# A change to a kernel

A Trainium2 kernel in raw Bass. Each change is traced through the code before it is run; then its result is given, and at the end why.

## The inputs

From the reference program:

~~~python
kernel_name = 'mk_vit_tower_d2_tok_img256_r4_a0c09e'
~~~

The reference program's inputs, by name, type and shape:

~~~text
x: float32 [8, 3, 128, 128]
L0_tok_Wp: float32 [768, 64]
L0_tok_bp: float32 [64]
L0_tok_W1: float32 [2, 64]
L0_tok_b1: float32 [64]
L0_tok_W2: float32 [64, 64]
L0_tok_b2: float32 [64]
L0_attn_Wq: float32 [512, 64]
L0_attn_Wk: float32 [64, 64]
L0_attn_Wv: float32 [64, 64]
L0_attn_Wo: float32 [64, 512]
L0_ffn_attention_mask: float32 [8, 1, 1, 1024]
L0_ffn_wr: float32 [64, 1]
L0_ffn_br: float32 [1]
L0_ffn_w1: float32 [64, 256]
L0_ffn_b1: float32 [256]
L0_ffn_w2: float32 [256, 64]
L0_ffn_b2: float32 [64]
L1_attn_edge_index: int32 [2, 16384]
L1_attn_edge_attr: float32 [16384, 3]
L1_attn_Wq: float32 [64, 64]
L1_attn_bq: float32 [64]
L1_attn_Wk: float32 [64, 64]
L1_attn_bk: float32 [64]
L1_attn_Wv: float32 [64, 64]
L1_attn_bv: float32 [64]
L1_attn_Wo: float32 [64, 64]
L1_attn_bo: float32 [64]
L1_attn_We: float32 [3, 8]
L1_attn_be: float32 [8]
L1_ffn_router_w: float32 [8, 64]
L1_ffn_w1: float32 [8, 64, 64]
L1_ffn_b1: float32 [8, 64]
L1_ffn_w2: float32 [8, 64, 64]
L1_ffn_b2: float32 [8, 64]
~~~

## The kernel

This version passes the check below. Parts that the changes do not touch are left out, as marked.

~~~python
import numpy as np
import concourse.bass as bass
from concourse import mybir
from contextlib import ExitStack
P = 128
BATCH, CH, SIDE, PATCH = 8, 3, 128, 16
NP = SIDE // PATCH
TOK = NP * NP
D = 64
HEADS = 8
HD = D // HEADS
EXPERTS = 8
HID = 4 * D
KX = CH * PATCH * PATCH // P
SC0 = 1.0 / float(np.sqrt(np.float32(8)))
SC0_INV = float(np.nextafter(np.float32(1) / np.float32(SC0), np.float32(4)))
FIELDS = {
    "wp": [("Wp", P, KX * D)],
    "pos": [("posW2", D + 2, D), ("posW1", 3, D), ("grid", 3, P)],
    "ident": [("ident", P, P)],
    "attn0": [("Wq0", P, 4 * D), ("Wk0", P, D), ("WoT", P, 4 * D), ("col_idx", P, 1), ("row_pow", P, 2)],
    "both": [("WvT", D, 2 * D), ("w1f", D, HID), ("wr", D, 1), ("Wq1", D, 2 * P), ("Wk1", D, 2 * P), ("Wv1", D, D)],
# ... lines 23 to 29 left out
TWICE = ("both",)
def width(group):
    return sum(n for _, _, n in FIELDS[group])
def vit_tower(nc, I, packs, out):
# ... lines 34 to 37 left out
    ALU = mybir.AluOpType
    ACT = mybir.ActivationFunctionType
    X = mybir.AxisListType.X
    NT = BATCH * TOK
    SLOTS = NT // P
    HALF = NT // 2
    EDGES = I["L1_attn_edge_index"].shape[1]
    ROWE = EDGES // P
    KSEL = max(1, TOK // 2) - 1
    EPS = 1e-5
    WARM = 12
    EXPO = 127
    ABSENT = D * EXPO
    ctx = ExitStack()
    with ctx:
        def sb(name, shape, dt=fp32):
            return ctx.enter_context(nc.sbuf_tensor(name, shape, dt))
        def sem(name):
            return ctx.enter_context(nc.semaphore(name))
        pack = {g: sb(f"pack_{g}", [P, width(g)]) for g in FIELDS}
        at = {}
# ... lines 59 to 72 left out
        WqP = at["Wq1"].rearrange("d (g n) -> d g n", g=2)
        WkP = at["Wk1"].rearrange("d (g n) -> d g n", g=2)
        Wv1, Wo1, bv_rep, bo_rep, WeB, bq1, bk1 = (at[n] for n in ("Wv1", "Wo1", "bv_rep", "bo_rep", "We", "bq1", "bk1"))
# ... lines 76 to 91 left out
        bq_scaled = sb("bq_scaled", [P, 2])
        G = sb("G", [P, HEADS, D])
# ... lines 94 to 110 left out
        xC = [sb(f"xC{i}", [P, HALF]) for i in range(3)]
# ... lines 112 to 132 left out
        WoS = sb("WoS", [P, SLOTS, HEADS, D])
        hid = sb("hid", [P, 2, NT])
        wdiag = sb("wdiag", [P, 4, TOK])
        wcol = sb("wcol", [P, 4])
        equal_h = sb("equal_h", [P, 4, TOK], bf16)
        tie_h = sb("tie_h", [P, 4, TOK], bf16)
        qT1 = sb("qT1", [P, 2, NT])
        kT1 = sb("kT1", [P, 2, NT])
        vB = sb("vB", [P, BATCH, 4, 2 * (HD + 1)])
        top1 = sb("top1", [P, SLOTS, HEADS])
        E1 = sb("E1", [P, SLOTS, HEADS, TOK])
        ET = sb("ET", [P, SLOTS, 4, P])
        rden = sb("rden", [P, SLOTS, HEADS])
        ctxn = sb("ctxn", [P, SLOTS, D])
        ctxT = sb("ctxT", [D, NT])
        lg = sb("lg", [P, SLOTS, EXPERTS])
        lgd = sb("lgd", [P, SLOTS, EXPERTS])
        lgt = sb("lgt", [P, SLOTS, EXPERTS])
        better = sb("better", [P, 3, SLOTS * EXPERTS, EXPERTS])
        erank = sb("erank", [P, SLOTS * EXPERTS])
        esel = sb("esel", [P, SLOTS, EXPERTS])
        esum = sb("esum", [P, SLOTS])
        mhalf = sb("mhalf", [P, SLOTS, EXPERTS])
        comb = sb("comb", [P, SLOTS, EXPERTS])
        combT = sb("combT", [EXPERTS, NT])
# ... lines 158 to 162 left out
        psum = ctx.enter_context(nc.psum_tensor("psum", [P, 8, 512], fp32))
        B = [psum[:, i, :] for i in range(8)]
# ... lines 165 to 167 left out
        in_attr, out_done = sem("in_attr"), sem("out_done")
        s_warm, const_half, const_edge, const_l1, const_moe = (sem(n) for n in
                                                               ("warm_ready", "const_half", "const_edge", "const_l1", "const_moe"))
        s_blk, s_centre, s_swap = sem("mean64_ready"), sem("centre_ready"), sem("swap_ready")
        s_posh, s_posh_ev, s_g, s_g_ev, s_bq = sem("posh_ps"), sem("posh_ready"), sem("g_ps"), sem("g_ready"), sem("bq_scaled")
        s_hot, s_expo, s_expo_ev = sem("onehot_ready"), sem("expo_ps"), sem("expo_read")
        s_key, s_keyT = sem("key_ready"), sem("keyT_ps")
        s_edge, s_attrT, s_attrT_ev = sem("edge_ready"), sem("attrT_ps"), sem("attrT_ready")
        s_eb, s_biasP, s_kb, s_kb_ev = sem("edgebias_ps"), sem("biasP_ready"), sem("kbias_ps"), sem("kbias_ready")
        s_emb = sem("emb_ps")
        s_h, s_hc, s_sq, s_var, s_lv, s_rs, s_x = (sem("h_ready"), sem("centred_ps"), sem("square_ready"), sem("variance_ps"),
# ... lines 179 to 181 left out
                                               sem("v0_ready"))
        s_sc0, s_mx0, s_sub0, s_exp0 = sem("scores0_ps"), sem("max0_done"), sem("shifted0_ps"), sem("exp0_done")
        s_sum0, s_rinv, s_wos, s_wosd = sem("sum0_done"), sem("rinv_ready"), sem("wos_ready"), sem("wos3_ready")
        s_m0, s_m0_ev, s_o0 = sem("mix0_ps"), sem("mix0_ready"), sem("attn0_ps")
        s_wr, s_hid, s_gelu, s_y = sem("weights_ps"), sem("hid_ps"), sem("gelu_ready"), sem("ffn_ps")
        s_cmp, s_rank, s_gate, s_yg, s_res = (sem("ahead_ready"), sem("rank_ps"), sem("gate_ready"), sem("gated_ready"),
                                              sem("residual_ready"))
        s_h2, s_hR = sem("h2_ready"), sem("h2_rows_ps")
        s_vec = sem("vector_step")
        s_q1, s_q1_ev, s_k1, s_k1_ev = sem("q1_ps"), sem("q1_ready"), sem("k1_ps"), sem("k1_ready")
        s_v1, s_v1_ev, s_h2b = sem("v1_ps"), sem("v1_ready"), sem("h2_bias_ready")
        s_sc1, s_mx1, s_sub1, s_exp1 = sem("scores1_ps"), sem("max1_done"), sem("shifted1"), sem("exp1_done")
        s_et, s_et_ev_a, s_et_ev_v, s_av = sem("ET_ps"), sem("ET_ready_act"), sem("ET_ready_dve"), sem("ctx_ps")
        s_ctx, s_ctxT, s_ctxT_ev, s_o1 = sem("ctx_ready"), sem("ctxT_ps"), sem("ctxT_ready"), sem("attn1_ps")
        s_h3, s_st, s_mv, s_v3, s_rstd = sem("h3_ready"), sem("stats_done"), sem("meanvar_done"), sem("var_ready"), sem("rstd_ready")
        s_xn, s_xt, s_xt_ev, s_res3 = sem("xn_ready"), sem("xT_ps"), sem("xT_ready"), sem("res3_ready")
        s_lg, s_lgd, s_lgt, s_comb = sem("logits_ps"), sem("logit_gap"), sem("logit_tanh"), sem("comb_ready")
        s_eh, s_eg, s_cr, s_gs = sem("expert_hid_ps"), sem("expert_gelu"), sem("comb_rep_ps"), sem("expert_scaled")
        s_ct, s_ct_ev, s_fin, s_out_v, s_out_a = sem("combT_ps"), sem("combT_ready"), sem("moe_ps"), sem("out_dve"), sem("out_act")
        s_c3, s_c3_ev = sem("comb3T_ps"), sem("comb3T_ready")
        C3 = B[3][0:3 * EXPERTS, 0:NT // 2].bitcast(bf16)
        block = ctx.enter_context(nc.Block())
        def bc(ap, axis, n):
            u = ap.unsqueeze(axis)
            shape = list(u.shape)
            shape[axis] = n
            return u.broadcast_to(shape)
        @block.sync
        def _(sp):
            def load(dst, src, s):
                sp.dma_start(dst, src).then_inc(s, 16)
# ... lines 213 to 228 left out
        def _(pool):
# ... lines 230 to 234 left out
            for c in range(2):
                half = slice(c * D, (c + 1) * D)
                gp.memset(mean64[half, half], 1.0 / D).then_inc(s_blk, 1)
                pool.wait_ge(s_blk, c + 2)
            gp.memset(eps[:, :], EPS).then_inc(s_blk, 1)
# ... lines 240 to 245 left out
            gp.tensor_copy(ident_h[:, :], ident).then_inc(const_moe, 1)
            gp.memset(ones_h[:, :], 1.0).then_inc(const_l1, 1)
            gp.memset(biasP[:, :, :], 0.0).then_inc(const_l1, 1)
            gp.memset(attr[:, :], 1.0).then_inc(const_l1, 1)
            gp.memset(vB[:, :, :, :], 0.0).then_inc(const_l1, 1)
            pool.wait_ge(const_l1, 4)
            for u in range(2):
                gp.memset(vB[u * TOK:(u + 1) * TOK, :, :, u * (HD + 1) + HD:u * (HD + 1) + HD + 1], 1.0).then_inc(const_l1, 1)
                pool.wait_ge(const_l1, 5 + u)
            def scaled_Wo(s):
                pool.wait_ge(s_rinv, s + 1)
                for u in range(1 if s == 3 else 0, 2):
                    gp.tensor_tensor(WoS[:, s, 4 * u:4 * u + 4, :].rearrange("p (b n) d -> p b n d", b=2),
                                     bc(WoT[:, 2 * u:2 * u + 2, :], 1, 2),
                                     bc(top0[:, 2, s, 4 * u:4 * u + 4].rearrange("p (b n) -> p b n", b=2), 3, D),
                                     ALU.mult).then_inc(s_wos, 1)
            scaled_Wo(0)
            scaled_Wo(1)
# ... lines 264 to 269 left out
            pool.wait_ge(s_x, 2)
            gp.tensor_tensor(resT[:, :], hT[1][:, :], xC[1][:, :], ALU.add).then_inc(s_res, 1)
            pool.wait_ge(in_moe, 16)
            gp.tensor_copy(sel3[:, :, :].rearrange("k q m -> k (q m)"), at["sel3"]).then_inc(const_moe, 1)
            pool.wait_ge(s_yg, 1)
            pool.wait_ge(s_res, 1)
            gp.tensor_tensor(hT[2][:, :], resT[:, :], yG[:, :], ALU.add).then_inc(s_h2, 1)
            pool.wait_ge(const_half, 1)
            for c in range(2):
# ... lines 279 to 281 left out
            for c in range(2):
                pool.wait_ge(s_xn, c + 1)
                sl = slice(2 * c, 2 * c + 2)
                gp.tensor_tensor(res3[:, sl, :], h3[:, sl, :], xn[:, sl, :], ALU.add).then_inc(s_res3, 1)
        @block.scalar
        def _(act):
            sc = nc.scalar
            act.dma_start(ids[:, :], I["L1_attn_edge_index"][1, :].rearrange("(p e) -> p e", p=P)).then_inc(in_ids, 16)
            act.dma_start(pack["pos"][0:D + 2, :], packs["pos"][0:D + 2, :]).then_inc(in_pos, 16)
            act.dma_start(Xt[:, :, 2:4, :], packs["x"][:, :, 2:4, :]).then_inc(in_x[1], 16)
            act.dma_start(pack["ident"][:, :], packs["ident"]).then_inc(in_ident, 16)
            sc.preload_act_table_set("natural_log_exp_and_others")
            def deviation(k):
                HC, V = ((B[1], B[2]), (B[7], B[0]), (B[0], B[1]))[k]
                act.wait_ge(s_hc, k + 1)
                sc.activation(sq[k][:, :], HC[:, 0:HALF], ACT.Square).then_inc(s_sq, 1)
                act.wait_ge(s_blk, 4)
                act.wait_ge(s_var, k + 1)
                sc.activation(lv[k][:, :], V[:, 0:HALF], ACT.Ln, bias=eps[:, 0:1]).then_inc(s_lv, 1)
                act.wait_ge(s_lv, k + 1)
                sc.activation(rs[k][:, :], lv[k][:, :], ACT.Exp, scale=-0.5).then_inc(s_rs, 1)
            act.wait_ge(s_posh, 1)
            sc.activation(posh[0:D, :], B[4][0:D, 0:P], ACT.Relu).then_inc(s_posh_ev, 1)
            act.wait_ge(s_emb, 1)
            sc.activation(hT[0][:, :], B[0][:, 0:HALF], ACT.Copy).then_inc(s_h, 1)
            deviation(0)
            for u in range(2):
                act.wait_ge(s_q0, 2 * u + 1)
                sc.activation(q0[:, 0, 2 * u:2 * u + 2, :], B[4 + u][:, :].rearrange("p (q t) -> p q t", q=2),
                              ACT.Copy).then_inc(s_q0_a, 1)
            act.wait_ge(s_v0, 1)
            sc.activation(v0[:, :, :], psum[:, 2:4, 0:HALF], ACT.Copy).then_inc(s_v0_ev, 1)
            def mixed(s):
                act.wait_ge(s_m0, s + 1)
                sc.activation(M0[:, s, :], B[2 * s][:, 0:D], ACT.Copy).then_inc(s_m0_ev, 1)
            for s in range(SLOTS):
                act.wait_ge(s_sub0, s + 1)
                sc.activation(E0[:, s, :, :].rearrange("p (m q) t -> p m (q t)", m=2), psum[:, 2 * s:2 * s + 2, 0:HALF],
                              ACT.Exp, scale=SC0).then_inc(s_exp0, 1)
                if s >= 2:
                    mixed(s - 2)
            mixed(2)
            mixed(3)
            act.wait_ge(in_mid, 16)
            sc.activation(bq_scaled[:, :], bq1, ACT.Copy, scale=SC0).then_inc(s_bq, 1)
            deviation(1)
            sc.preload_act_table(ACT.Gelu_apprx_tanh)
            for k in range(2):
                act.wait_ge(s_hid, k + 1)
                sc.activation(hid[:, k, :].rearrange("p (c t) -> p c t", c=2), psum[:, 2 * k:2 * k + 2, 0:HALF],
                              ACT.Gelu_apprx_tanh, bias=b1f[:, k:k + 1]).then_inc(s_gelu, 1)
            sc.preload_act_table_set("natural_log_exp_and_others")
            deviation(2)
            act.wait_ge(s_bq, 1)
            for c in range(2):
                act.wait_ge(s_q1, c + 1)
                for g in range(2):
                    sc.activation(qT1[:, g, c * HALF:(c + 1) * HALF], B[4 + 2 * c][:, g * HALF:(g + 1) * HALF],
                                  ACT.Identity, bias=bq_scaled[:, g:g + 1], scale=SC0).then_inc(s_q1_ev, 1)
            def exp1(s):
                act.wait_ge(s_sub1, s + 1)
                sc.activation(E1[:, s, :, :], E1[:, s, :, :], ACT.Exp).then_inc(s_exp1, 1)
            def et_copy(s):
                act.wait_ge(s_et, s + 1)
                bank = B[(2, 3, 6, 2)[s]]
                sc.activation(ET[:, s, :, :].rearrange("p q n -> p (q n)"), bank[:, :], ACT.Copy).then_inc(s_et_ev_a, 1)
            exp1(0)
            exp1(1)
            et_copy(0)
            et_copy(1)
            exp1(2)
            exp1(3)
            et_copy(2)
            sc.preload_act_table(ACT.Gelu)
            for c in range(2):
                act.wait_ge(s_ctxT, c + 1)
                bank = (B[7], B[0])[c]
                sc.activation(ctxT[:, c * HALF:(c + 1) * HALF], bank[0:D, 0:HALF], ACT.Copy).then_inc(s_ctxT_ev, 1)
            for c in range(2):
                act.wait_ge(s_xt, c + 1)
                sc.activation(xT[:, c * HALF:(c + 1) * HALF], B[c][0:D, 0:HALF], ACT.Copy).then_inc(s_xt_ev, 1)
            act.wait_ge(in_moe, 16)
            for q in range(4):
                if q == 2:
                    act.wait_ge(s_lgd, 1)
                    sc.activation(lgt[:, :, :], lgd[:, :, :], ACT.Tanh, scale=0.5).then_inc(s_lgt, 1)
                act.wait_ge(s_eh, q + 1)
                sc.activation(ge[:, q, :], B[4 + q][:, :], ACT.Gelu, bias=b1e[:, q:q + 1]).then_inc(s_eg, 1)
            act.wait_ge(s_ct, 1)
            sc.activation(combT[:, :], B[4][0:EXPERTS, :], ACT.Copy).then_inc(s_ct_ev, 1)
            act.wait_ge(s_fin, 1)
            act.wait_ge(s_out_v, 1)
            sc.activation(h4[:, 2:4, :].rearrange("p s d -> p (s d)"), B[5][:, P:2 * P], ACT.Copy).then_inc(s_out_a, 1)
        @block.vector
        def _(dve):
            ve = nc.vector
            step = [0]
            def link(ins):
                step[0] += 1
                ins.then_inc(s_vec, 1)
                dve.wait_ge(s_vec, step[0])
# ... lines 383 to 392 left out
            def hot(k):
                ve.tensor_tensor(onehot[:, 16 * k:16 * k + 16, :], bc(idb[:, k, :], 1, 16), iota16[:, :, :],
                                 ALU.is_equal).then_inc(s_hot, 1)
# ... lines 396 to 402 left out
            def normal(k):
                HC = (B[1], B[7], B[0])[k]
                dve.wait_ge(s_hc, k + 1)
                dve.wait_ge(s_rs, k + 1)
                ve.tensor_tensor(xC[k][:, :], HC[:, 0:HALF], rs[k][:, :], ALU.mult).then_inc(s_x, 1)
            dve.wait_ge(s_g, 1)
            ve.tensor_copy(G[:, 0:HEADS:2, :], B[6][:, 0:256].rearrange("p (q c) -> p q c", c=D)).then_inc(s_g_ev, 1)
# ... lines 410 to 419 left out
            def softmax0_max(s):
                S = psum[:, 2 * s:2 * s + 2, 0:HALF].rearrange("p m (q t) -> p m q t", t=TOK)
                dve.wait_ge(s_sc0, s + 1)
                ve.tensor_reduce(top0[:, 0, s, :].rearrange("p (m q) -> p m q", m=2), S, X, ALU.max,
                                 negate=True).then_inc(s_mx0, 1)
            def softmax0_sum(s):
                dve.wait_ge(s_exp0, s + 1)
                ve.tensor_reduce(top0[:, 1, s, :], E0[:, s, :, :], X, ALU.add).then_inc(s_sum0, 1)
                dve.wait_ge(s_sum0, s + 1)
                ve.reciprocal(top0[:, 2, s, :], top0[:, 1, s, :]).then_inc(s_rinv, 1)
# ... lines 430 to 435 left out
            link(ve.tensor_tensor(last[:, 2, :], last[:, 1, :], expo[:, :, 0], ALU.max))
            ve.tensor_scalar(last[:, 0, :], last[:, 2, :], float(D), col_idx, ALU.mult, ALU.add).then_inc(s_key, 1)
            softmax0_max(2)
            softmax0_sum(0)
# ... lines 440 to 449 left out
            ve.tensor_tensor(WoS[:, 3, 0:4, :].rearrange("p (b n) d -> p b n d", b=2),
                             bc(WoT[:, 0:2, :], 1, 2),
                             bc(top0[:, 2, 3, 0:4].rearrange("p (b n) -> p b n", b=2), 3, D),
                             ALU.mult).then_inc(s_wosd, 1)
            dve.wait_ge(s_h, 1)
            dve.wait_ge(s_o0, 4)
            for b in range(2):
                old, new = (h.rearrange("p (j b n) -> p j b n", j=2, n=TOK)[:, :, b, :] for h in (hT[0], hT[1]))
                ins = ve.tensor_tensor(new, old, B[1 + 4 * b][:, 0:P].rearrange("p (j n) -> p j n", j=2), ALU.add)
            ins.then_inc(s_h, 1)
            normal(1)
# ... lines 461 to 463 left out
            dve.wait_ge(in_mid, 16)
            link(ve.tensor_scalar(wB[:, :, :].rearrange("p b n -> p (b n)"), B[4][:, 0:HALF], br, None, ALU.add))
            link(ve.tensor_tensor(wdiag[:, :, :], wB[:, :, :], bc(eye2, 1, 4), ALU.mult))
            link(ve.tensor_reduce(wcol[:, :], wdiag[:, :, :], X, ALU.add))
            ve.tensor_tensor(ahead_h[:, :, :], wB[:, :, :], bc(wcol[:, :], 2, TOK), ALU.is_gt).then_inc(s_cmp, 1)
            link(ve.tensor_tensor(equal_h[:, :, :], wB[:, :, :], bc(wcol[:, :], 2, TOK), ALU.is_equal))
            ve.tensor_tensor(tie_h[:, :, :], equal_h[:, :, :], bc(earlier, 1, 4), ALU.mult).then_inc(s_cmp, 1)
            dve.wait_ge(s_rank, 1)
            ve.scalar_tensor_tensor(gateB[:, :], B[5][:, 0:HALF], float(TOK - 1 - KSEL), wB[:, :, :].rearrange("p b n -> p (b n)"),
                                    ALU.is_gt, ALU.mult).then_inc(s_gate, 1)
            dve.wait_ge(s_gate, 1)
            dve.wait_ge(s_y, 1)
            ve.tensor_tensor(yG[:, :], B[6][:, 0:HALF], gateB[:, :], ALU.mult).then_inc(s_yg, 1)
            dve.wait_ge(s_eb, 1)
            dve.wait_ge(const_l1, 2)
            ve.tensor_scalar(biasP[:, :, :].rearrange("j g (h k) -> j g h k", h=4)[:, :, :, HD:HD + 1].rearrange("j g h k -> j g (h k)"),
                             B[7][0:TOK, D:D + HEADS].rearrange("j (g h) -> j g h", g=2), edge[:, 1:2], None, ALU.mult).then_inc(s_biasP, 1)
            normal(2)
            dve.wait_ge(s_kb, 1)
            for g in range(2):
                ins = ve.tensor_scalar(kbias[:, g, :], B[7][:, g * TOK:(g + 1) * TOK], bk1[:, g:g + 1],
                                       None, ALU.add)
            ins.then_inc(s_kb_ev, 1)
            dve.wait_ge(s_kb_ev, 1)
            for c in range(2):
                dve.wait_ge(s_k1, c + 1)
                for g in range(2):
                    ve.tensor_tensor(kT1[:, g, c * HALF:(c + 1) * HALF].rearrange("p (b n) -> p b n", n=TOK),
                                     B[5 + 2 * c][:, g * HALF:(g + 1) * HALF].rearrange("p (b n) -> p b n", n=TOK),
                                     bc(kbias[:, g, :], 1, 4), ALU.add).then_inc(s_k1_ev, 1)
            dve.wait_ge(const_l1, 6)
            def softmax1_shift(s):
                c, j = s // 2, s % 2
                S = psum[:, 4 * c:4 * c + 4, j * P:(j + 1) * P].rearrange("p q (g t) -> p q g t", t=TOK)
                top = top1[:, s, :].rearrange("p (q g) -> p q g", g=2)
                dve.wait_ge(s_sc1, c + 1)
                ve.tensor_reduce(top, S, X, ALU.max).then_inc(s_mx1, 1)
                dve.wait_ge(s_mx1, s + 1)
                ve.tensor_tensor(E1[:, s, :, :].rearrange("p (q g) t -> p q g t", g=2), S, bc(top, 3, TOK),
                                 ALU.subtract).then_inc(s_sub1, 1)
            for s in range(SLOTS):
                softmax1_shift(s)
            dve.wait_ge(s_v1, 2)
            for u in range(2):
                half = slice(u * TOK, (u + 1) * TOK)
                ins = ve.tensor_tensor(vB[half, :, :, u * (HD + 1):u * (HD + 1) + HD].rearrange("p (c b) q k -> p c b q k", c=2),
                                       psum[half, 0:2, 0:HALF].rearrange("p c (b q k) -> p c b q k", b=4, k=HD)[:, :, :, 4 * u:4 * u + 4, :],
                                       bc(bc(bv_rep[half, :].rearrange("p (q k) -> p q k", k=HD)[:, 4 * u:4 * u + 4, :], 1, 4), 1, 2),
                                       ALU.add)
            ins.then_inc(s_v1_ev, 1)
            dve.wait_ge(s_et, 4)
            ve.tensor_copy(ET[:, 3, :, :].rearrange("p q n -> p (q n)"), B[2][:, :]).then_inc(s_et_ev_v, 1)
            for c in range(2):
                sl = slice(2 * c, 2 * c + 2)
                C = (B[4], B[5])[c][:, 0:2 * HEADS * (HD + 1)].rearrange("p (s q k) -> p s q k", s=2, k=HD + 1)
                dve.wait_ge(s_av, c + 1)
                link(ve.reciprocal(rden[:, sl, :], C[:, :, :, HD]))
                for g in range(2):
                    ins = ve.tensor_tensor(ctxn[:, sl, 32 * g:32 * g + 32].rearrange("p s (q k) -> p s q k", k=HD),
                                           C[:, :, g:HEADS:2, 0:HD], bc(rden[:, sl, g:HEADS:2], 3, HD), ALU.mult)
                ins.then_inc(s_ctx, 1)
            dve.wait_ge(s_hR, 1)
            ve.tensor_tensor(res2[:, :, :].rearrange("p (c j) d -> p c j d", c=2),
                             B[6][:, 0:HALF].rearrange("p (j c d) -> p c j d", j=2, c=2),
                             bc(bc(bo_rep, 1, 2), 1, 2), ALU.add).then_inc(s_h2b, 1)
            def ln_norm(c):
                dve.wait_ge(s_rstd, c + 1)
                for s in (2 * c, 2 * c + 1):
                    ins = ve.tensor_scalar(xn[:, s, :], h3[:, s, :], mv[:, s, 0:1], rstd[:, s:s + 1], ALU.subtract, ALU.mult)
                ins.then_inc(s_xn, 1)
            for c in range(2):
                sl = slice(2 * c, 2 * c + 2)
                dve.wait_ge(s_o1, c + 1)
                dve.wait_ge(s_h2b, 1)
                ve.tensor_tensor(h3[:, sl, :], res2[:, sl, :], (B[1], B[2])[c][:, 0:P].rearrange("p (s d) -> p s d", s=2),
                                 ALU.add).then_inc(s_h3, 1)
                dve.wait_ge(s_h3, c + 1)
                for s in (2 * c, 2 * c + 1):
# ... lines 542 to 545 left out
                dve.wait_ge(s_mv, 2 * c + 2)
                ve.tensor_scalar(var[:, 2 * c:2 * c + 2], mv[:, 2 * c:2 * c + 2, 1], EPS, None, ALU.add).then_inc(s_v3, 1)
            ln_norm(0)
            ln_norm(1)
            dve.wait_ge(s_lg, 1)
            link(ve.tensor_copy(lg[:, :, :].rearrange("p s e -> p (s e)"), B[3][:, 0:SLOTS * EXPERTS]))
            dve.wait_ge(in_moe, 16)
            other = bc(lg[:, :, :], 2, EXPERTS)
            own = bc(lg[:, :, :], 3, EXPERTS)
            bt = [better[:, n, :, :].rearrange("p (s e) f -> p s e f", e=EXPERTS) for n in range(3)]
            link(ve.tensor_tensor(bt[0], other, own, ALU.is_equal))
            link(ve.tensor_tensor(bt[1], bt[0], bc(earlier8, 1, SLOTS), ALU.mult))
            link(ve.tensor_tensor(bt[2], other, own, ALU.is_gt))
            link(ve.tensor_tensor(bt[0], bt[1], bt[2], ALU.add))
# ... lines 560 to 567 left out
            dve.wait_ge(s_lgt, 1)
            ve.scalar_tensor_tensor(comb[:, :, :], lgt[:, :, :], 1.0, mhalf[:, :, :], ALU.add, ALU.mult).then_inc(s_comb, 1)
            ve.scalar_tensor_tensor(comb3[:, :, 0, :], lgt[:, :, :], 1.0, mhalf[:, :, :], ALU.add, ALU.mult).then_inc(s_comb, 1)
            dve.wait_ge(s_comb, 2)
            link(ve.tensor_tensor(comb3[:, :, 1, :], comb[:, :, :], comb3[:, :, 0, :], ALU.subtract))
# ... lines 573 to 576 left out
            for q in range(4):
                dve.wait_ge(s_eg, q + 1)
                dve.wait_ge(s_cr, q + 1)
                ve.tensor_tensor(gs[:, q, :], ge[:, q, :], (B[2], B[1], B[0], B[3])[q][:, :], ALU.mult).then_inc(s_gs, 1)
            dve.wait_ge(s_fin, 1)
            ve.tensor_copy(h4[:, 0:2, :].rearrange("p s d -> p (s d)"), B[5][:, 0:P]).then_inc(s_out_v, 1)
        @block.tensor
        def _(pe):
            mm = nc.tensor.matmul
            rows = [slice(c * D, (c + 1) * D) for c in range(2)]
            def tr(o, i, n):
                return nc.tensor.transpose(o, i, ident[0:n, 0:n])
            def keep_clock(bank, n):
                for _ in range(n):
                    mm(B[bank][:, :], lhsT=warm[:, 0:P], rhs=warm[:, :], start=True, stop=True)
# ... lines 592 to 594 left out
            def embed(i):
                pe.wait_ge(in_x[i], 16)
                for q in range(2 * i, 2 * i + 2):
                    for c in range(2):
                        mm(B[0][rows[c], 0:HALF], lhsT=Wp[:, q, :], rhs=Xt[:, c, q, :], start=(q == 0), stop=False)
# ... lines 600 to 612 left out
            def last_rows(k):
                pe.wait_ge(s_hot, k + 1)
                pe.wait_ge(const_edge, 2)
                for j in range(16 * k, 16 * k + 16):
                    ins = mm(B[0][:, 2 * j:2 * j + 2], lhsT=onehot[:, j, :], rhs=row_pow[:, :], start=True, stop=True)
                ins.then_inc(s_expo, 1)
# ... lines 619 to 633 left out
            pe.wait_ge(s_x, 1)
            mm(B[1][:, 0:HALF], lhsT=swap[:, :], rhs=xC[0][:, :], start=True, stop=True).then_inc(s_xs, 1)
            pe.wait_ge(s_g_ev, 2)
            for u in range(2):
# ... lines 638 to 665 left out
            def shift0(s):
                pe.wait_ge(s_mx0, s + 1)
                for m in range(2):
                    ins = mm(B[2 * s + m][:, 0:HALF], lhsT=ident, rhs=bc(top0[:, 0, s, 4 * m:4 * m + 4], 2, TOK),
                             start=False, stop=True, skip_group_check=True)
                ins.then_inc(s_sub0, 1)
# ... lines 672 to 685 left out
            def out0(s):
                c, j = s // 2, s % 2
                pe.wait_ge(s_m0_ev, s + 1)
                pe.wait_ge(s_v0_ev, 1)
                pe.wait_ge(s_exp0, 3)
                for b in range(2):
                    tok = slice((2 * j + b) * TOK, (2 * j + b + 1) * TOK)
                    ins = mm(B[1 + 4 * b][rows[c], j * TOK:(j + 1) * TOK], lhsT=M0[rows[b], s, :], rhs=v0[rows[b], c, tok],
                             start=True, stop=True)
                ins.then_inc(s_o0, 1)
# ... lines 696 to 709 left out
            pe.wait_ge(s_exp0, 2)
            tr(B[3][0:TOK, 0:P], last[:, 0, :], P).then_inc(s_keyT, 1)
            mix0(0)
            out0(0)
# ... lines 714 to 726 left out
            pe.wait_ge(in_mid, 16)
            keep_clock(2, 5)
            pe.wait_ge(s_edge, 1)
            pe.wait_ge(s_x, 2)
            for k in range(2):
                for c in range(2):
                    ins = mm(B[2 * k + c][:, 0:HALF], lhsT=w1f[rows[c], k * P:(k + 1) * P],
                             rhs=xC[1][rows[c], :], start=True, stop=True)
                ins.then_inc(s_hid, 1)
                if k == 0:
                    for c in range(2):
                        ins = mm(B[4][rows[c], 0:HALF], lhsT=wr[rows[c], :].broadcast_to([D, D]), rhs=xC[1][rows[c], :],
                                 start=True, stop=True)
                    ins.then_inc(s_wr, 1)
            pe.wait_ge(in_attr, 16)
            pe.wait_ge(const_l1, 3)
            tr(B[7][0:4, 0:TOK], attr[:, :], TOK).then_inc(s_attrT, 1)
            for c in range(2):
                mm(B[6][rows[c], 0:HALF], lhsT=b2f, rhs=bc(ones_row, 1, 2), start=True, stop=False)
            pe.wait_ge(s_attrT_ev, 1)
            mm(B[7][0:TOK, D:D + HEADS], lhsT=attrT[:, :], rhs=WeB, start=True, stop=True).then_inc(s_eb, 1)
            keep_clock(5, 4)
            for k in range(2):
                pe.wait_ge(s_gelu, k + 1)
                for c in range(2):
                    ins = mm(B[6][rows[c], 0:HALF], lhsT=w2f[:, k, :], rhs=hid[:, k, c * HALF:(c + 1) * HALF], start=False,
                             stop=(k == 1))
            ins.then_inc(s_y, 1)
            pe.wait_ge(const_l1, 1)
            for n, bits in enumerate((ahead_h, tie_h)):
                pe.wait_ge(s_cmp, n + 1)
                for c in range(2):
                    ins = mm(B[5][rows[c], 0:HALF], lhsT=ones_h[rows[c], :], rhs=bits[rows[c], :, :].rearrange("p b n -> p (b n)"),
                             start=(n == 0), stop=(n == 1))
            ins.then_inc(s_rank, 1)
            pe.wait_ge(s_res, 1)
            mm(B[0][:, 0:HALF], lhsT=centre[:, :], rhs=resT[:, :], start=True, stop=False)
            keep_clock(4, 3)
            pe.wait_ge(s_yg, 1)
            mm(B[0][:, 0:HALF], lhsT=centre[:, :], rhs=yG[:, :], start=False, stop=True).then_inc(s_hc, 1)
            pe.wait_ge(s_biasP, 1)
            for g in range(2):
                ins = mm(B[7][:, g * TOK:(g + 1) * TOK], lhsT=biasP[:, g, :], rhs=ident[0:TOK, 0:TOK],
                         start=True, stop=True)
            ins.then_inc(s_kb, 1)
            pe.wait_ge(s_sq, 3)
            mm(B[1][:, 0:HALF], lhsT=mean64[:, :], rhs=sq[2][:, :], start=True, stop=True).then_inc(s_var, 1)
            keep_clock(4, 5)
            pe.wait_ge(s_x, 3)
            for W, first, done in ((WqP, 4, s_q1), (WkP, 5, s_k1)):
                if first == 5:
                    pe.wait_ge(s_kb_ev, 1)
                for g in range(2):
                    for c in range(2):
                        ins = mm(B[first + 2 * c][:, g * HALF:(g + 1) * HALF], lhsT=W[rows[c], g, :], rhs=xC[2][rows[c], :],
                                 start=True, stop=True)
                        if g == 1:
                            ins.then_inc(done, 1)
            def scores1(c):
                pe.wait_ge(s_q1_ev, 2 * c + 2)
                pe.wait_ge(s_k1_ev, 2 * c + 2)
                for j in range(2):
                    for g in range(2):
                        col = (2 * j + g) * TOK
                        for hh in range(4):
                            rows_ = slice(32 * hh, 32 * hh + HD + 1)
                            for b in range(2):
                                tok = c * HALF + j * P + b * TOK
                                ins = mm(B[4 * c + hh][b * D:(b + 1) * D, col:col + TOK], lhsT=qT1[rows_, g, tok:tok + TOK],
                                         rhs=kT1[rows_, g, tok:tok + TOK], start=True, stop=True)
                ins.then_inc(s_sc1, 1)
            def values1(c):
                pe.wait_ge(s_sub1, 2)
                for b in range(4):
                    for u in range(2):
                        ins = mm(B[c][rows[u], b * D:(b + 1) * D], lhsT=xC[2][rows[c], b * TOK:(b + 1) * TOK],
                                 rhs=Wv1[rows[c], :], start=True, stop=True)
                ins.then_inc(s_v1, 1)
            def probsT(s):
                pe.wait_ge(s_exp1, s + 1)
                bank = B[(2, 3, 6, 2)[s]]
                for q in range(4):
                    ins = tr(bank[:, q * P:(q + 1) * P], E1[:, s, 2 * q:2 * q + 2, :], P)
                ins.then_inc(s_et, 1)
            def context(c):
                for j in range(2):
                    s = 2 * c + j
                    if s < 3:
                        pe.wait_ge(s_et_ev_a, s + 1)
                    else:
                        pe.wait_ge(s_et_ev_v, 1)
                    for q in range(4):
                        for b in range(2):
                            col = (j * 4 + q) * 2 * (HD + 1)
                            ins = mm((B[4], B[5])[c][b * D:(b + 1) * D, col:col + 2 * (HD + 1)],
                                     lhsT=ET[:, s, q, b * TOK:(b + 1) * TOK], rhs=vB[:, 2 * s + b, q, :], start=True, stop=True)
                ins.then_inc(s_av, 1)
            scores1(0)
            pe.wait_ge(s_k1_ev, 4)
            keep_clock(4, 8)
            scores1(1)
            values1(0)
            values1(1)
            probsT(0)
            probsT(1)
            pe.wait_ge(s_sub1, 4)
            keep_clock(7, 4)
            probsT(2)
            pe.wait_ge(s_v1_ev, 1)
            context(0)
            keep_clock(7, 3)
            probsT(3)
            context(1)
            pe.wait_ge(s_h2, 1)
            for j in range(2):
                ins = tr(B[6][:, j * P:(j + 1) * P], hT[2][:, j * P:(j + 1) * P], P)
            ins.then_inc(s_hR, 1)
            keep_clock(3, 5)
            for c in range(2):
                pe.wait_ge(s_ctx, c + 1)
                for j in range(2):
                    ins = tr((B[7], B[0])[c][0:D, j * P:(j + 1) * P], ctxn[:, 2 * c + j, :], P)
                ins.then_inc(s_ctxT, 1)
            for c in range(2):
                pe.wait_ge(s_ctxT_ev, c + 1)
                for j in range(2):
                    s = 2 * c + j
                    ins = mm((B[1], B[2])[c][:, j * D:(j + 1) * D], lhsT=ctxT[:, s * P:(s + 1) * P], rhs=Wo1,
                             start=True, stop=True)
                ins.then_inc(s_o1, 1)
            pe.wait_ge(s_ctxT_ev, 2)
            keep_clock(0, 11)
            for c in range(2):
                pe.wait_ge(s_xn, c + 1)
                for j in range(2):
                    ins = tr(B[c][0:D, j * P:(j + 1) * P], xn[:, 2 * c + j, :], P)
                ins.then_inc(s_xt, 1)
                if c == 0:
                    pe.wait_ge(s_h3, 1)
                    keep_clock(1, 3)
            pe.wait_ge(s_h3, 2)
            keep_clock(2, 3)
            pe.wait_ge(in_moe, 16)
            pe.wait_ge(s_xt_ev, 2)
# ... lines 871 to 879 left out
            F = B[5]
# ... lines 881 to 906 left out
_OUTS = [((8, 64, 64), 'float32')]
def kernel(**inputs):
# ... lines 909 to 913 left out
    I = {name: _np.asarray(value) for name, value in inputs.items()}
    f4 = _np.float32
    def blocks(a, axis):
        a = _np.moveaxis(a, axis, -1)
        o = _np.zeros(a.shape[:-1] + (2, 4, 32), f4)
        o[..., :HD] = a.reshape(a.shape[:-1] + (2, 4, HD))
        return o.reshape(a.shape[:-1] + (2, P))
    n = _np.arange(NP, dtype=f4) / f4(NP - 1)
    t = _np.arange(P) % TOK
    grid = _np.stack([_np.tile(_np.repeat(n, NP), 2), _np.tile(_np.tile(n, NP), 2), _np.ones(P, f4)])
# ... lines 924 to 933 left out
    sel3[_np.arange(3 * EXPERTS), _np.tile(e8, 3)] = 1
# ... lines 935 to 977 left out
        for name, rows, cols in parts:
# ... lines 979 to 985 left out
    for name in list(arrays):
        a = arrays.pop(name)
        arrays[f"in_{name}_dram"] = a
        packs[name] = nc.dram_tensor(f"in_{name}_dram", a.shape, _mybir.dt.from_np(a.dtype), kind="ExternalInput").ap()
    args = {}
    for name in ("L1_attn_edge_index", "L1_attn_edge_attr"):
        a = _np.ascontiguousarray(I[name])
        arrays[f"in_{name}_dram"] = a
        args[name] = nc.dram_tensor(f"in_{name}_dram", a.shape, _mybir.dt.from_np(a.dtype), kind="ExternalInput").ap()
    outs = []
    for i, (shape, dtype) in enumerate(_OUTS):
        dt = _mybir.dt.from_np(_np.dtype(dtype))
        outs.append(nc.dram_tensor(f"out_{i}_dram", shape, dt, kind="ExternalOutput").ap())
# ... lines 999 to 1002 left out
~~~

## The check

Each version is built for the chip and then run in the instruction-level simulator with its race detector on. The run must end, and the outputs must be finite and agree with the reference within bounds. A version can fail by a data race, a semaphore race, a deadlock, NaN or inf, wrong values, a read of memory that it has not written, or a refusal by the build. The simulator fills memory that was never written with NaN and refuses most reads of bytes that still belong to an earlier tile.

## Change 1, to the kernel above

~~~diff
--- before.py
+++ after.py
@@ -142,6 +142,8 @@
         top1 = sb("top1", [P, SLOTS, HEADS])
         E1 = sb("E1", [P, SLOTS, HEADS, TOK])
         ET = sb("ET", [P, SLOTS, 4, P])
+        bvT = sb("bvT", [D, P])
+        bo_all = sb("bo_all", [P, D])
         rden = sb("rden", [P, SLOTS, HEADS])
         ctxn = sb("ctxn", [P, SLOTS, D])
         ctxT = sb("ctxT", [D, NT])
@@ -191,6 +193,9 @@
         s_q1, s_q1_ev, s_k1, s_k1_ev = sem("q1_ps"), sem("q1_ready"), sem("k1_ps"), sem("k1_ready")
         s_v1, s_v1_ev, s_h2b = sem("v1_ps"), sem("v1_ready"), sem("h2_bias_ready")
         s_sc1, s_mx1, s_sub1, s_exp1 = sem("scores1_ps"), sem("max1_done"), sem("shifted1"), sem("exp1_done")
+        s_q1_v, s_bv, s_bv_ev, s_bo, s_bo_ev = (sem("q1_ready_dve"), sem("bvT_ps"), sem("bvT_ready"), sem("bias_out_ps"),
+                                                 sem("bias_out_ready"))
+        s_v1_a = sem("v1_ready_act")
         s_et, s_et_ev_a, s_et_ev_v, s_av = sem("ET_ps"), sem("ET_ready_act"), sem("ET_ready_dve"), sem("ctx_ps")
         s_ctx, s_ctxT, s_ctxT_ev, s_o1 = sem("ctx_ready"), sem("ctxT_ps"), sem("ctxT_ready"), sem("attn1_ps")
         s_h3, s_st, s_mv, s_v3, s_rstd = sem("h3_ready"), sem("stats_done"), sem("meanvar_done"), sem("var_ready"), sem("rstd_ready")
@@ -330,11 +335,13 @@
                 act.wait_ge(s_hid, k + 1)
                 sc.activation(hid[:, k, :].rearrange("p (c t) -> p c t", c=2), psum[:, 2 * k:2 * k + 2, 0:HALF],
                               ACT.Gelu_apprx_tanh, bias=b1f[:, k:k + 1]).then_inc(s_gelu, 1)
+            act.wait_ge(s_bv, 1)
+            sc.activation(bvT[:, :], B[5][0:D, HALF:HALF + P], ACT.Copy).then_inc(s_bv_ev, 1)
             sc.preload_act_table_set("natural_log_exp_and_others")
             deviation(2)
             act.wait_ge(s_bq, 1)
             for c in range(2):
-                act.wait_ge(s_q1, c + 1)
+                act.wait_ge(s_q1, 2 * c + 2)
                 for g in range(2):
                     sc.activation(qT1[:, g, c * HALF:(c + 1) * HALF], B[4 + 2 * c][:, g * HALF:(g + 1) * HALF],
                                   ACT.Identity, bias=bq_scaled[:, g:g + 1], scale=SC0).then_inc(s_q1_ev, 1)
@@ -343,13 +350,18 @@
                 sc.activation(E1[:, s, :, :], E1[:, s, :, :], ACT.Exp).then_inc(s_exp1, 1)
             def et_copy(s):
                 act.wait_ge(s_et, s + 1)
-                bank = B[(2, 3, 6, 2)[s]]
+                bank = B[2 + s % 2]
                 sc.activation(ET[:, s, :, :].rearrange("p q n -> p (q n)"), bank[:, :], ACT.Copy).then_inc(s_et_ev_a, 1)
             exp1(0)
             exp1(1)
             et_copy(0)
+            exp1(2)
             et_copy(1)
-            exp1(2)
+            act.wait_ge(s_v1, 2)
+            act.wait_ge(const_l1, 6)
+            sc.activation(vB[0:TOK, :, :, 0:HD].rearrange("p (c b) q k -> p c b q k", c=2),
+                          psum[0:TOK, 0:2, 0:HALF].rearrange("p c (b q k) -> p c b q k", b=4, k=HD)[:, :, :, 0:4, :],
+                          ACT.Copy).then_inc(s_v1_a, 1)
             exp1(3)
             et_copy(2)
             sc.preload_act_table(ACT.Gelu)
@@ -480,6 +492,8 @@
                              B[7][0:TOK, D:D + HEADS].rearrange("j (g h) -> j g h", g=2), edge[:, 1:2], None, ALU.mult).then_inc(s_biasP, 1)
             normal(2)
             dve.wait_ge(s_kb, 1)
+            dve.wait_ge(s_bo, 1)
+            ve.tensor_tensor(bo_all[:, :], bo_rep, B[4][:, HALF:HALF + D], ALU.add).then_inc(s_bo_ev, 1)
             for g in range(2):
                 ins = ve.tensor_scalar(kbias[:, g, :], B[7][:, g * TOK:(g + 1) * TOK], bk1[:, g:g + 1],
                                        None, ALU.add)
@@ -504,15 +518,10 @@
             for s in range(SLOTS):
                 softmax1_shift(s)
             dve.wait_ge(s_v1, 2)
-            for u in range(2):
-                half = slice(u * TOK, (u + 1) * TOK)
-                ins = ve.tensor_tensor(vB[half, :, :, u * (HD + 1):u * (HD + 1) + HD].rearrange("p (c b) q k -> p c b q k", c=2),
-                                       psum[half, 0:2, 0:HALF].rearrange("p c (b q k) -> p c b q k", b=4, k=HD)[:, :, :, 4 * u:4 * u + 4, :],
-                                       bc(bc(bv_rep[half, :].rearrange("p (q k) -> p q k", k=HD)[:, 4 * u:4 * u + 4, :], 1, 4), 1, 2),
-                                       ALU.add)
-            ins.then_inc(s_v1_ev, 1)
+            ve.tensor_copy(vB[TOK:P, :, :, HD + 1:2 * HD + 1].rearrange("p (c b) q k -> p c b q k", c=2),
+                           psum[TOK:P, 0:2, 0:HALF].rearrange("p c (b q k) -> p c b q k", b=4, k=HD)[:, :, :, 4:8, :]).then_inc(s_v1_ev, 1)
             dve.wait_ge(s_et, 4)
-            ve.tensor_copy(ET[:, 3, :, :].rearrange("p q n -> p (q n)"), B[2][:, :]).then_inc(s_et_ev_v, 1)
+            ve.tensor_copy(ET[:, 3, :, :].rearrange("p q n -> p (q n)"), B[3][:, :]).then_inc(s_et_ev_v, 1)
             for c in range(2):
                 sl = slice(2 * c, 2 * c + 2)
                 C = (B[4], B[5])[c][:, 0:2 * HEADS * (HD + 1)].rearrange("p (s q k) -> p s q k", s=2, k=HD + 1)
@@ -523,9 +532,10 @@
                                            C[:, :, g:HEADS:2, 0:HD], bc(rden[:, sl, g:HEADS:2], 3, HD), ALU.mult)
                 ins.then_inc(s_ctx, 1)
             dve.wait_ge(s_hR, 1)
+            dve.wait_ge(s_bo_ev, 1)
             ve.tensor_tensor(res2[:, :, :].rearrange("p (c j) d -> p c j d", c=2),
                              B[6][:, 0:HALF].rearrange("p (j c d) -> p c j d", j=2, c=2),
-                             bc(bc(bo_rep, 1, 2), 1, 2), ALU.add).then_inc(s_h2b, 1)
+                             bc(bc(bo_all[:, :], 1, 2), 1, 2), ALU.add).then_inc(s_h2b, 1)
             def ln_norm(c):
                 dve.wait_ge(s_rstd, c + 1)
                 for s in (2 * c, 2 * c + 1):
@@ -752,6 +762,8 @@
                     ins = mm(B[6][rows[c], 0:HALF], lhsT=w2f[:, k, :], rhs=hid[:, k, c * HALF:(c + 1) * HALF], start=False,
                              stop=(k == 1))
             ins.then_inc(s_y, 1)
+            tr(B[5][0:D, HALF:HALF + P], bv_rep, P).then_inc(s_bv, 1)
+            pe.wait_ge(s_bv_ev, 1)
             pe.wait_ge(const_l1, 1)
             for n, bits in enumerate((ahead_h, tie_h)):
                 pe.wait_ge(s_cmp, n + 1)
@@ -759,9 +771,10 @@
                     ins = mm(B[5][rows[c], 0:HALF], lhsT=ones_h[rows[c], :], rhs=bits[rows[c], :, :].rearrange("p b n -> p (b n)"),
                              start=(n == 0), stop=(n == 1))
             ins.then_inc(s_rank, 1)
+            mm(B[4][:, HALF:HALF + D], lhsT=bvT[:, :], rhs=Wo1, start=True, stop=True).then_inc(s_bo, 1)
             pe.wait_ge(s_res, 1)
             mm(B[0][:, 0:HALF], lhsT=centre[:, :], rhs=resT[:, :], start=True, stop=False)
-            keep_clock(4, 3)
+            keep_clock(2, 3)
             pe.wait_ge(s_yg, 1)
             mm(B[0][:, 0:HALF], lhsT=centre[:, :], rhs=yG[:, :], start=False, stop=True).then_inc(s_hc, 1)
             pe.wait_ge(s_biasP, 1)
@@ -771,11 +784,11 @@
             ins.then_inc(s_kb, 1)
             pe.wait_ge(s_sq, 3)
             mm(B[1][:, 0:HALF], lhsT=mean64[:, :], rhs=sq[2][:, :], start=True, stop=True).then_inc(s_var, 1)
-            keep_clock(4, 5)
+            keep_clock(2, 5)
             pe.wait_ge(s_x, 3)
-            for W, first, done in ((WqP, 4, s_q1), (WkP, 5, s_k1)):
-                if first == 5:
-                    pe.wait_ge(s_kb_ev, 1)
+            pe.wait_ge(s_bo_ev, 1)
+            pe.wait_ge(s_kb_ev, 1)
+            for W, first, done in ((WkP, 5, s_k1), (WqP, 4, s_q1)):
                 for g in range(2):
                     for c in range(2):
                         ins = mm(B[first + 2 * c][:, g * HALF:(g + 1) * HALF], lhsT=W[rows[c], g, :], rhs=xC[2][rows[c], :],
@@ -804,7 +817,9 @@
                 ins.then_inc(s_v1, 1)
             def probsT(s):
                 pe.wait_ge(s_exp1, s + 1)
-                bank = B[(2, 3, 6, 2)[s]]
+                bank = B[2 + s % 2]
+                if s >= 2:
+                    pe.wait_ge(s_et_ev_a, s - 1)
                 for q in range(4):
                     ins = tr(bank[:, q * P:(q + 1) * P], E1[:, s, 2 * q:2 * q + 2, :], P)
                 ins.then_inc(s_et, 1)
@@ -822,20 +837,19 @@
                                      lhsT=ET[:, s, q, b * TOK:(b + 1) * TOK], rhs=vB[:, 2 * s + b, q, :], start=True, stop=True)
                 ins.then_inc(s_av, 1)
             scores1(0)
-            pe.wait_ge(s_k1_ev, 4)
-            keep_clock(4, 8)
             scores1(1)
+            pe.wait_ge(s_sub1, 2)
+            keep_clock(3, 4)
+            probsT(0)
             values1(0)
             values1(1)
-            probsT(0)
             probsT(1)
+            probsT(2)
+            probsT(3)
             pe.wait_ge(s_sub1, 4)
-            keep_clock(7, 4)
-            probsT(2)
+            pe.wait_ge(s_v1_a, 1)
             pe.wait_ge(s_v1_ev, 1)
             context(0)
-            keep_clock(7, 3)
-            probsT(3)
             context(1)
             pe.wait_ge(s_h2, 1)
             for j in range(2):
~~~

### Trace

1. Hunks in order.
 - Buffers `bvT` [64,128] and `bo_all` [128,64] are added.
 - Semaphores `s_q1_v, s_bv, s_bv_ev, s_bo, s_bo_ev, s_v1_a` are added.
 - ScalarE copies `B[5][0:D, HALF:HALF+P]` to `bvT` before `deviation(2)`. Its q1 wait changes from `c + 1` to `2 * c + 2`.
 - ScalarE `et_copy` uses `B[2 + s % 2]`, `exp1(2)` moves up, and ScalarE writes half of `vB`.
 - VectorE adds the `bo_all` sum from `B[4]`, keeps only the second half of `vB` as a plain copy, reads `B[3]` for ET slot 3, and uses `bo_all` in `res2`.
 - TensorE adds a transpose of `bv_rep` into `B[5]` and a matmul into `B[4]`. It moves `keep_clock` from bank 4 to bank 2, issues K before Q behind waits on `s_bo_ev` and `s_kb_ev`, changes the banks in `probsT`, and reorders the tail.

2. Space: per partition `bvT` adds 128·4 = 512 bytes and `bo_all` adds 64·4 = 256 bytes. The total cannot be formed, since many `sb` lines are left out, and the growth is small.

3. Does the transpose into `B[5]` clobber something? `keep_clock(5, 4)` precedes it on the same queue. The matmuls into `B[5]` for the rank follow `pe.wait_ge(s_bv_ev, 1)`, so ScalarE has finished reading before they write. ScalarE reads after `act.wait_ge(s_bv, 1)`. Shapes: `bv_rep` is [128,64], so the output is [64,128] in columns 256 to 383, within the bank. In the before version bank 5 held `B[1 + 4 * b]` outputs for `hT[1]`, read by VectorE before `normal(1)`. TensorE has since waited `s_x` at 2, which `normal(1)` raises, though `s_x` itself follows that read on the VectorE queue. Closed.

4. Could that handshake form a cycle? TensorE reaches the transpose after `s_gelu` is 2. ScalarE reaches `act.wait_ge(s_bv, 1)` directly after its two Gelu activations, which need only `s_hid`. No loop here. The load of `bv_rep` and of `Wo1` sits in the left-out field list, so their input semaphore cannot be read; TensorE has waited `in_mid` at 16.

5. The bias matmul: `lhsT=bvT[:, :]` has 64 partitions, and `rhs=Wo1` is consumed as 64 rows, giving [128,64] in `B[4][:, 256:320]`. `bvT` is written under `s_bv_ev`, which TensorE has waited for. Could VectorE still be reading `B[4]` for `wB`? The rank matmuls wait `s_cmp`, whose increments follow the linked `wB` read, so that read is over. VectorE reads the new columns after `dve.wait_ge(s_bo, 1)`. No other matmul hits `B[4]` until `pe.wait_ge(s_bo_ev, 1)`, because both warm-up runs went to bank 2. The Trainium skill's PSUM page makes bank × quadrant the unit that must be kept apart; these waits keep it so.

6. Bank 2 for the warm-ups: its last reader is the Gelu activation k = 1, on banks 2 and 3. TensorE has waited `s_gelu` at 2 before the last `B[6]` matmuls, so that reader has ended. `deviation(2)` uses banks 0 and 1. Clean.

7. Do the new waits before K and Q hold TensorE for ever? `s_bo_ev` and `s_kb_ev` come from VectorE after `normal(2)`, `s_kb` and `s_bo`. `normal(2)` needs `s_rs` at 3 from ScalarE `deviation(2)`, which needs `s_hc` and `s_var`, both issued by TensorE before the waits. All reachable.

8. Count `s_q1` against its new wait. The loop now is `for W, first, done in ((WkP, 5, s_k1), (WqP, 4, s_q1))`, and the increment is the untouched `if g == 1: ins.then_inc(done, 1)`, inside the c loop.
 - K pass: g = 0 gives none; g = 1, c = 0 gives `s_k1` = 1; g = 1, c = 1 gives `s_k1` = 2.
 - Q pass: g = 0 gives none; g = 1, c = 0 gives `s_q1` = 1; g = 1, c = 1 gives `s_q1` = 2.
 The final value of `s_q1` is 2.

9. ScalarE runs `act.wait_ge(s_q1, 2 * c + 2)`. For c = 0 it needs 2, which arrives, and it raises `s_q1_ev` to 2 with g = 0 and 1. For c = 1 it needs 4. Does anything else raise `s_q1`? The printed lines show only this loop as its source. The diff has no hunk between `@@ -771,11 +784,11 @@` and `@@ -804,7 +817,9 @@`, so the increment condition between them was not altered. The passing version waited for 1 and 2, which fits a total of 2 exactly. Would dropping `if g == 1` have supplied 4? Yes, but that condition still stands. The wait for 4 is never met, so ScalarE stops there.

10. What follows from it: TensorE `scores1(0)` needs `s_q1_ev` at 2 and `s_k1_ev` at 2, and both come. Its increment makes `s_sc1` 1. `scores1(1)` needs `s_q1_ev` at 4; only 2 are given, so TensorE stops. VectorE does `softmax1_shift(0)` and `(1)`, then waits `s_sc1` at 2 in slot 2 and stops. GpSimd reaches `pool.wait_ge(s_xn, 1)` and cannot pass. The output never leaves.

11. Is there a race earlier than that point? `scores1(0)` writes banks 0 to 3. The last reads there, `deviation(2)` on `B[1]` and `normal(2)` on `B[0]`, are closed by `pe.wait_ge(s_x, 3)`, as the third `s_x` waits for `s_rs` at 3. ScalarE reading `B[4]` and `B[6]` for c = 0 begins only after all Q matmuls. VectorE reads banks 5 and 7 after `s_k1`; TensorE by then writes `B[4]` and `B[6]` for Q. No shared bank.

12. The remaining places, briefly. `probsT(2)` rewrites bank 2 behind `s_et_ev_a` at 1 and `probsT(3)` bank 3 behind 2. VectorE reads `B[3]` after `s_et` at 4. The two halves of `vB` have `s_v1_a` and `s_v1_ev` before `context(0)`. ScalarE's `vB` write follows `const_l1` at 6. Moving the v bias past the softmax is sound, since normalised weights sum to 1 and both use head order 4u + q. `s_q1_v` is declared and never raised or awaited, which harms nothing. Apart from the forming of the moved bias, none of these is reached before step 9's stop.

13. Weighing: one fault is found, certain on every schedule. `s_q1` ends at 2 and ScalarE waits for 4. Nothing earlier among the printed lines races, misreads or breaks an operand rule. The forecast is that the run will stop with ScalarE, TensorE and VectorE waiting on each other.

Verdict before the run: it deadlocks (chance of passing: 3 in 100).

### Result

The version deadlocked.

~~~text
DeadlockException: Deadlock detected!
simulate(): machine quiescent with 28 timeline(s) still parked — deadlock:
  core 0 I-117: parked on SemWait { wait: SyncWait { sync_type: semaphore, id: 204, ant_name: Some("var_ready"), wait_mode: sem_ge_imm, wait_value: Some(1), wait_reg: None }, receive_overhead_ns: 35 }
  core 0 I-193: parked on SemWait { wait: SyncWait { sync_type: semaphore, id: 176, ant_name: Some("q1_ps"), wait_mode: sem_ge_imm, wait_value: Some(4), wait_reg: None }, receive_overhead_ns: 8 }
[cut]
~~~

## Trying a fix

Steps 8 and 9 found this fault: the second parked line waits for `q1_ps` at 4, while the Q pass raises it to 2. The first line's `var_ready` at 1 is downstream; its waiter is not printed and is likely GpSimd's. The message is cut after two of 28 timelines.

~~~diff
--- before.py
+++ after.py
@@ -342,5 +342,5 @@
             act.wait_ge(s_bq, 1)
             for c in range(2):
-                act.wait_ge(s_q1, 2 * c + 2)
+                act.wait_ge(s_q1, c + 1)
                 for g in range(2):
                     sc.activation(qT1[:, g, c * HALF:(c + 1) * HALF], B[4 + 2 * c][:, g * HALF:(g + 1) * HALF],
~~~

The Q pass raises `s_q1` once per `c` at `g == 1`, so 1 certifies `B[4]` and 2 certifies `B[6]`. ScalarE then raises `s_q1_ev` to 4 and `scores1(1)` can issue. ScalarE may read `B[4]` while TensorE writes `B[6]`, a different bank. The risk is the tail that never ran: the split `vB` writes, the banks of `probsT` and the use of the moved bias in `res2`. Their printed waits and the head order close on a recount, so a pass is likely. Chance of passing: 88 in 100.

The patched version passed the check.

The run confirms that two increments satisfy both waits and that the tail, unreached before, now completes; the patched version was not run on a chip. The patch cures the fault and keeps K before Q, the moved bias and the split `vB` writes. Another place to mend is the loop's `if g == 1`, with the waits on `s_q1` and `s_k1` recounted. That `var_ready` is awaited by GpSimd remains a guess at left-out lines.

## Why change 1 failed

The rule is that a wait must not ask for more than the increments that can be made while it is still held. It comes from the code and the message. The passing kernel was protected by its wait `c + 1`, which asks for 1 and 2 against the two increments of the Q pass. A chip would be expected to hang too: the Trainium skill's page on debugging hangs lists unsatisfiable semaphore waits as a cause.

The trace in hindsight. The forecast of a deadlock was right. Steps 8 and 9 decided it.

Step 10 says "GpSimd reaches `pool.wait_ge(s_xn, 1)`". The message shows an instruction parked earlier in the chain, on `var_ready`. Its engine is not named and the lines before the `s_xn` wait are left out, so the place was a guess.

Step 11 says "ScalarE reading `B[4]` and `B[6]` for c = 0". `B[4 + 2 * c]` gives only `B[4]` for c = 0. The same step says "TensorE by then writes `B[4]` and `B[6]` for Q". When `s_k1` is 1, TensorE can still be writing `B[7]` for K while VectorE reads `B[5]`; those banks differ, so its "No shared bank" stands.

Step 13 says "waiting on each other". ScalarE waits for increments that no printed instruction makes; TensorE and VectorE wait downstream of it.

The first run left the places of step 12 that lie past the stop untested, and of step 11 the read of `B[6]`. The patched version ran through those places and passed, which bears out the finding of no race there. With its wait of `c + 1`, ScalarE no longer has to wait for all Q matmuls before it reads `B[4]`, as step 11 says of the first version.

To carry over. When a change alters the value of a semaphore wait, or the increments that feed it, count the increments that the code really makes, conditions such as `if g == 1` included. Compare each value awaited with those that can be made without that wait having passed.
